# A change to a kernel

A Trainium2 kernel in Tile for eight cores. Each change is traced through the code before it is run; then its result is given, and at the end why.

## The reference

~~~python
import numpy as np
import jax
import jax.numpy as jnp
def _softmax(x, axis=-1):
    return jax.nn.softmax(x, axis=axis)
def _gelu(x):
    return jax.nn.gelu(x, approximate=True)
def _silu(x):
    return jax.nn.silu(x)
def _sigmoid(x):
    return jax.nn.sigmoid(x)
def _layernorm(x, axis=-1, eps=1e-05):
    m = jnp.mean(x, axis=axis, keepdims=True)
    v = jnp.var(x, axis=axis, keepdims=True)
    return (x - m) / jnp.sqrt(v + eps)
def _scatter_add(tgt, idx, src, axis=0):
    return tgt.at[idx].add(src)
def _segment_sum(src, seg, n):
    return jax.ops.segment_sum(src, seg, n)
kernel_name = 'mk_adj_preln_d1_adj_r2_d87f23'
def setup_float32(seed: int=0):
    np.random.seed(seed)
    _w = jnp.asarray
    def _rec_inputs():
        import jax
        import jax.numpy as jnp
        _gk = jax.random.key(0)
        x = -0.0002928 + 1 * jax.random.normal(jax.random.fold_in(_gk, 1), (4096, 512), jnp.float32)
        _a = jax.random.bernoulli(jax.random.fold_in(_gk, 2), 0.000976562, (4096, 4096))
        _a = jnp.logical_or(_a, jnp.swapaxes(_a, -1, -2))
        _a = jnp.logical_or(_a, jnp.eye(4096, dtype=bool))
        _af = _a.astype(jnp.float32)
        adj = _af
        return (x, adj)
    x, adj = _rec_inputs()
    def _L0_gnn_setup():
        import jax, jax.numpy as jnp
        import numpy as np
        import math
        SENT_DIM = 512
        N_SENT = 2048
        key = jax.random.key(0)
        ks = jax.random.split(key, 8)
        D = SENT_DIM
        s = 1.0 / math.sqrt(D)
        return {'sent_embed': jax.random.normal(ks[0], (N_SENT, D), dtype=jnp.float32), 'adj_tensor': jax.random.randint(ks[1], (N_SENT, N_SENT), 0, 2).astype(jnp.float32), 'W_q': jax.random.uniform(ks[2], (D, D), jnp.float32, -s, s), 'b_q': jax.random.uniform(ks[3], (D,), jnp.float32, -s, s), 'W_k': jax.random.uniform(ks[4], (D, D), jnp.float32, -s, s), 'b_k': jax.random.uniform(ks[5], (D,), jnp.float32, -s, s), 'W_v': jax.random.uniform(ks[6], (D, D), jnp.float32, -s, s), 'b_v': jax.random.uniform(ks[7], (D,), jnp.float32, -s, s)}
    _L0_gnn_all = _L0_gnn_setup()
    _L0_gnn_in = {k: v for k, v in _L0_gnn_all.items() if k in ('W_q', 'b_q', 'W_k', 'b_k', 'W_v', 'b_v')}
    del _L0_gnn_all
    return {'x': x, 'adj': adj, 'L0_gnn_W_q': _L0_gnn_in['W_q'], 'L0_gnn_b_q': _L0_gnn_in['b_q'], 'L0_gnn_W_k': _L0_gnn_in['W_k'], 'L0_gnn_b_k': _L0_gnn_in['b_k'], 'L0_gnn_W_v': _L0_gnn_in['W_v'], 'L0_gnn_b_v': _L0_gnn_in['b_v']}
def reference_float32(x, adj, L0_gnn_W_q, L0_gnn_b_q, L0_gnn_W_k, L0_gnn_b_k, L0_gnn_W_v, L0_gnn_b_v):
    import jax
    import jax.numpy as jnp
    def _L0_gnn_ref(sent_embed, adj_tensor, W_q, b_q, W_k, b_k, W_v, b_v):
        import jax, jax.numpy as jnp
        import numpy as np
        import math
        SENT_DIM = 512
        N_SENT = 2048
        q = sent_embed @ W_q.T + b_q
        k = sent_embed @ W_k.T + b_k
        v = sent_embed @ W_v.T + b_v
        scale = 1.0 / math.sqrt(sent_embed.shape[-1])
        z = scale * (q @ k.T)
        spare_z = z * adj_tensor
        spare_z = jnp.where(spare_z == 0.0, jnp.asarray(-10000.0, spare_z.dtype), spare_z)
        attn = jax.nn.softmax(spare_z, axis=1)
        out = attn @ v
        return jax.nn.relu(out)
    h = jnp.maximum(_layernorm(x, axis=-1), 0.0)
    x = x + _L0_gnn_ref(h, adj, L0_gnn_W_q, L0_gnn_b_q, L0_gnn_W_k, L0_gnn_b_k, L0_gnn_W_v, L0_gnn_b_v)
    return x
_drawn_inputs = setup_float32
def setup_float32(seed=0):
    import zlib
    import numpy as np
    out = dict(_drawn_inputs(seed))
    spreads = {}
    factors = {'L0_gnn_W_q': 5.579,
     'L0_gnn_b_q': 8.0,
     'L0_gnn_W_k': 5.623,
     'L0_gnn_b_k': 8.0,
     'L0_gnn_b_v': 3.31}
    for name, (base, spread) in spreads.items():
        noise = np.random.default_rng([zlib.crc32(name.encode()), seed]).standard_normal(out[name].shape)
        drawn = base * np.exp(spread * noise) if base else spread * noise
        out[name] = jnp.asarray(drawn.astype(out[name].dtype))
    for name, factor in factors.items():
        out[name] = (out[name] * factor).astype(out[name].dtype)
    return out
def setup_inputs():
    return {k: jnp.asarray(v).astype(jnp.bfloat16) for k, v in setup_float32(0).items()}
def reference(**inputs):
    out = reference_float32(**{k: v.astype(jnp.float32) for k, v in inputs.items()})
    return jax.tree.map(lambda v: v.astype(jnp.bfloat16), out)
~~~

## The kernel

This version passes the check below.

~~~python
import math
from concourse import mybir
import concourse.bass as bass
from concourse.masks import make_identity
A = mybir.AluOpType
F = mybir.ActivationFunctionType
BF = mybir.dt.bfloat16
F32 = mybir.dt.float32
G = [list(range(8))]
U = 1.0e4
def input_shard_spec():
    return {
        "x": (("core_a", "core_b", "hbm"), None),
        "adj": (("core_a", "core_b", "hbm"), None),
    }
def kernel(tc, ins, outs):
    nc = tc.nc
    P = 128
    D = 512
    x, adj = ins["x"], ins["adj"]
    Wq, Wk, Wv = ins["L0_gnn_W_q"], ins["L0_gnn_W_k"], ins["L0_gnn_W_v"]
    bq, bk, bv = ins["L0_gnn_b_q"], ins["L0_gnn_b_k"], ins["L0_gnn_b_v"]
    out = outs[0]
    psc = 1.0 / math.sqrt(D) / U
    with (
        tc.sbuf_pool(name="c", bufs=1) as cp,
        tc.sbuf_pool(name="w", bufs=2) as wp,
        tc.psum_pool(name="pz", bufs=2) as pz,
        tc.psum_pool(name="po", bufs=2) as po,
        tc.psum_pool(name="pm", bufs=2) as pm,
    ):
        xin = cp.tile([P, 4, D], BF, name="xin")
        for n in range(4):
            eng = nc.sync if n % 2 == 0 else nc.scalar
            eng.dma_start(out=xin[:, n, :], in_=x[n * P : (n + 1) * P, :])
        wk = cp.tile([P, 4, D], BF, name="wk")
        wq = cp.tile([P, 4, D], BF, name="wq")
        wv = cp.tile([P, 4, D], BF, name="wv")
        nc.scalar.dma_start(out=wq[:], in_=Wq.rearrange("(c p) d -> p c d", p=P))
        nc.sync.dma_start(out=wk[:], in_=Wk.rearrange("(c p) d -> p c d", p=P))
        bs = cp.tile([8, P], BF, name="bs")
        nc.scalar.dma_start(out=bs[0:4, :], in_=bq[:].rearrange("(c p) -> c p", p=P))
        nc.scalar.dma_start(out=bs[4:8, :], in_=bk[:].rearrange("(c p) -> c p", p=P))
        nc.sync.dma_start(out=wv[:], in_=Wv.rearrange("(c p) d -> p c d", p=P))
        bvb = cp.tile([P, D], BF, name="bvb")
        nc.scalar.dma_start(out=bvb[:], in_=bv[:].unsqueeze(0).to_broadcast([P, D]))
        adjs = []
        for q in range(4):
            a_ = cp.tile([P, 8, D], BF, name=f"adj{q}")
            nc.sync.dma_start(out=a_[:].rearrange("p r n -> p (r n)"), in_=adj[q * P : (q + 1) * P, :])
            adjs.append(a_)
        idn = cp.tile([P, P], BF, name="idn")
        make_identity(nc, idn[:])
        eps = cp.tile([P, 1], F32, name="eps")
        nc.vector.memset(eps[:], 1e-5)
        hT = cp.tile([P, 4, D], BF, name="hT")
        kT = [cp.tile([P, 8, 4, P], BF, name=f"kT{n}") for n in range(4)]
        for n in range(4):
            st = wp.tile([P, 6], F32, name="st")
            nc.vector.bn_stats(out=st[:], in_=xin[:, n, :])
            mv = wp.tile([P, 2], F32, name="mv")
            nc.vector.bn_aggr(out=mv[:], in_=st[:])
            sd = wp.tile([P, 1], F32, name="sd")
            nc.scalar.activation(out=sd[:], in_=mv[:, 1:2], func=F.Sqrt, bias=eps[:])
            rs = wp.tile([P, 1], F32, name="rs")
            nc.vector.reciprocal(out=rs[:], in_=sd[:])
            xn = wp.tile([P, D], BF, name="xn")
            nc.vector.tensor_scalar(out=xn[:], in0=xin[:, n, :], scalar1=mv[:, 0:1], scalar2=rs[:], op0=A.subtract, op1=A.mult)
            pt = pm.tile([P, 4, P], BF, name="pt", tag="pm")
            for c in range(4):
                nc.tensor.transpose(pt[:, c, :], xn[:, c * P : (c + 1) * P], idn[:])
            nc.scalar.activation(out=hT[:, :, n * P : (n + 1) * P], in_=pt[:], func=F.Relu)
        with tc.collective(replica_groups=G, shared_outs=[k[:] for k in kT], sems=4) as cc:
            for n in range(4):
                inc = cc.remote_dma_broadcast_einops(kT[n][:], hT[:, :, n * P : (n + 1) * P], remote_sem=cc.sems[n], repeat="R p c f -> S p R c f")
            for n in range(4):
                cc.wait_inc(cc.sems[n], inc, acquire=[kT[n][:]])
        bpt = pm.tile([P, 8], BF, name="bpt", tag="pm")
        nc.tensor.transpose(bpt[:], bs[:], idn[0:8, 0:8])
        bT = cp.tile([P, 8], BF, name="bT")
        nc.vector.tensor_copy(out=bT[:], in_=bpt[:])
        M = cp.tile([P, 4, D], BF, name="M")
        for dc in range(4):
            mp = pm.tile([P, D], F32, name="mp", tag="pm")
            for ec in range(4):
                nc.tensor.matmul(mp[:], wq[:, ec, dc * P : (dc + 1) * P], wk[:, ec, :], start=ec == 0, stop=ec == 3)
            nc.scalar.activation(out=M[:, dc, :], in_=mp[:], func=F.Copy)
        vp = pm.tile([P, 16], F32, name="vp", tag="pm")
        for dc in range(4):
            for ec in range(4):
                nc.tensor.matmul(vp[:, dc : dc + 1], wk[:, ec, dc * P : (dc + 1) * P], bT[:, ec : ec + 1], start=ec == 0, stop=ec == 3)
            for ec in range(4):
                nc.tensor.matmul(vp[:, 4 + dc : 5 + dc], wq[:, ec, dc * P : (dc + 1) * P], bT[:, 4 + ec : 5 + ec], start=ec == 0, stop=ec == 3)
        bqb = cp.tile([P, 4, P], BF, name="bqb")
        nc.vector.tensor_copy(out=bqb[:], in_=bT[:, 0:4].unsqueeze(2).to_broadcast([P, 4, P]))
        for ec in range(4):
            nc.tensor.matmul(vp[:, 8:9], bqb[:, ec, :], bT[:, 4 + ec : 5 + ec], start=ec == 0, stop=ec == 3)
        pb = cp.tile([P, 4], F32, name="pb")
        nc.vector.tensor_scalar(out=pb[:], in0=vp[:, 0:4], scalar1=psc, scalar2=None, op0=A.mult)
        gT = cp.tile([P, 4], BF, name="gT")
        nc.vector.tensor_copy(out=gT[:], in_=vp[:, 4:8])
        bb = cp.tile([P, 1], F32, name="bb")
        nc.vector.tensor_copy(out=bb[:], in_=vp[:, 8:9])
        pT = cp.tile([P, 4, D], BF, name="pT", tag="wq")
        for c in range(4):
            pp = pm.tile([P, D], F32, name="pp", tag="pm")
            for dc in range(4):
                nc.tensor.matmul(pp[:], M[:, dc, c * P : (c + 1) * P], hT[:, dc, :], start=dc == 0, stop=dc == 3)
            nc.scalar.activation(out=pT[:, c, :], in_=pp[:], func=F.Identity, bias=pb[:, c : c + 1], scale=psc)
        cps = pm.tile([P, 4], F32, name="cps", tag="pm")
        for q in range(4):
            for dc in range(4):
                nc.tensor.matmul(cps[:, q : q + 1], hT[:, dc, q * P : (q + 1) * P], gT[:, dc : dc + 1], start=dc == 0, stop=dc == 3)
        cq = cp.tile([P, 4], F32, name="cq")
        nc.vector.tensor_scalar(out=cq[:], in0=cps[:], scalar1=bb[:], scalar2=psc, op0=A.add, op1=A.mult)
        wvT = cp.tile([P, 4, D], BF, name="wvT", tag="wk")
        for dc in range(4):
            wpt = pm.tile([P, D], BF, name="wpt", tag="pm")
            for ec in range(4):
                nc.tensor.transpose(wpt[:, ec * P : (ec + 1) * P], wv[:, ec, dc * P : (dc + 1) * P], idn[:])
            nc.scalar.activation(out=wvT[:, dc, :], in_=wpt[:], func=F.Copy)
        vs = cp.tile([P, 4, D], BF, name="vs", tag="wv")
        vall = [cp.tile([P, 8, D], BF, name=f"va{i}") for i in range(4)]
        for u in range(2):
            for s in range(2):
                vps = pm.tile([P, D], F32, name="vps", tag="pm")
                for dc in range(4):
                    nc.tensor.matmul(vps[:], hT[:, dc, 256 * u + s : 256 * u + 256 : 2], wvT[:, dc, :], start=dc == 0, stop=dc == 3)
                nc.vector.tensor_tensor(out=vs[:, 2 * u + s, :], in0=vps[:], in1=bvb[:], op=A.add)
        with tc.collective(replica_groups=G, shared_outs=[k[:] for k in vall], sems=4) as cc:
            for n in range(4):
                inc = cc.remote_dma_broadcast_einops(vall[n][:], vs[:, n, :], remote_sem=cc.sems[n], repeat="R p f -> S p R f")
            for n in range(4):
                cc.wait_inc(cc.sems[n], inc, acquire=[vall[n][:]])
        def scores(q):
            t = wp.tile([P, 8, D], F32, name="t")
            mx = wp.tile([P, 4], F32, name="mx")
            for n in range(4):
                z = pz.tile([P, 2, 4, P], F32, name="z")
                for hf in range(2):
                    for c in range(4):
                        nc.tensor.matmul(z[:, hf, :, :], pT[:, c, q * P : (q + 1) * P], kT[n][:, 4 * hf : 4 * hf + 4, c, :], start=c == 0, stop=c == 3)
                tn = t[:, :, n * P : (n + 1) * P]
                nc.vector.scalar_tensor_tensor(out=tn, in0=z[:].rearrange("p h r n -> p (h r) n"), scalar=cq[:, q : q + 1], in1=adjs[q][:, :, n * P : (n + 1) * P], op0=A.add, op1=A.mult)
                ab = wp.tile([P, 8, P], BF, name="ab")
                nc.scalar.activation(out=ab[:], in_=tn, func=F.Abs)
                nc.scalar.activation(out=ab[:], in_=ab[:], func=F.Exp, scale=-1e30)
                nc.vector.tensor_tensor_reduce(out=tn, in0=tn, in1=ab[:], scale=1.0, scalar=-3e38, op0=A.subtract, op1=A.max, accum_out=mx[:, n : n + 1])
            nb = wp.tile([P, 1], F32, name="nb")
            nc.vector.tensor_reduce(out=nb[:], in_=mx[:], op=A.max, axis=mybir.AxisListType.X)
            nc.vector.tensor_scalar(out=nb[:], in0=nb[:], scalar1=-U, scalar2=None, op0=A.mult)
            pr = cp.tile([P, 4, 16, 64], BF, name="pr")
            tv = t[:].rearrange("p r n -> p (r n)").rearrange("p (k a j) -> p a k j", a=4, j=64)
            sm = wp.tile([P, 2], F32, name="sm")
            for hf in range(2):
                nc.scalar.activation(out=pr[:, 2 * hf : 2 * hf + 2, :, :], in_=tv[:, 2 * hf : 2 * hf + 2, :, :], func=F.Exp, bias=nb[:], scale=U, accum_out=sm[:, hf : hf + 1])
            rv = wp.tile([P, 1], F32, name="rv")
            nc.vector.tensor_tensor(out=rv[:], in0=sm[:, 0:1], in1=sm[:, 1:2], op=A.add)
            nc.vector.reciprocal(out=rv[:], in_=rv[:])
            X = cp.tile([P, 4, 16, 64], BF, name="X")
            for a in range(4):
                for b in range(4):
                    nc.sync.dma_start(out=X[32 * a : 32 * a + 32, b, :, :], in_=pr[32 * b : 32 * b + 32, a, :, :])
            PT = wp.tile([P, 16, 4, 32], F32, name="PT")
            for b in range(4):
                nc.vector.transpose(out=PT[:, :, b, :], in_=X[:, b, :, :].bitcast(F32))
            return PT, rv
        def values(q, PT, rv):
            o = po.tile([P, D], F32, name="o")
            w = PT[:].rearrange("p k b q -> p k (b q)").bitcast(BF)
            i = 0
            for us in range(4):
                u, s = us // 2, us % 2
                for r in range(8):
                    nc.tensor.matmul(o[:], w[:, 2 * r + u, s::2], vall[us][:, r, :], start=i == 0, stop=i == 31)
                    i += 1
            ob = cp.tile([P, D], F32, name="ob")
            nc.scalar.activation(out=ob[:], in_=o[:], func=F.Relu, scale=rv[:])
            og = wp.tile([P, D], BF, name="og")
            nc.vector.tensor_tensor(out=og[:], in0=ob[:], in1=xin[:, q, :], op=A.add)
            oa = cp.tile([P, 8, D], BF, name="oa")
            with tc.collective(replica_groups=G, shared_outs=[oa[:]], sems=1) as cc:
                inc = cc.remote_dma_broadcast_einops(oa[:], og[:], remote_sem=cc.sems[0], repeat="R p f -> S p R f")
                cc.wait_inc(cc.sems[0], inc, acquire=[oa[:]])
            nc.sync.dma_start(out=out.rearrange("(r n p) d -> n p r d", r=8, n=4)[q], in_=oa[:])
        res = {}
        res[0] = scores(0)
        res[1] = scores(1)
        for q in range(4):
            values(q, *res[q])
            if q + 2 < 4:
                res[q + 2] = scores(q + 2)
~~~

## The check

Each version is built for the chip and then run in the instruction-level simulator with its race detector on. The run must end, and the outputs must be finite and agree with the reference within bounds. A version can fail by a data race, a semaphore race, a deadlock, NaN or inf, wrong values, a read of memory that it has not written, or a refusal by the build. The simulator fills memory that was never written with NaN and refuses most reads of bytes that still belong to an earlier tile. Tile gives a tile its slot at its first write; tiles of one tag take their slots in the order in which the code first writes them, while other ready work may be reordered; a deadlock over slots is found when the kernel is built.

## Change 1, to the kernel above

~~~diff
--- before.py
+++ after.py
@@ -9,10 +9,8 @@
 G = [list(range(8))]
 U = 1.0e4
 def input_shard_spec():
-    return {
-        "x": (("core_a", "core_b", "hbm"), None),
-        "adj": (("core_a", "core_b", "hbm"), None),
-    }
+    ranks = ("core_a", "core_b", "hbm")
+    return {"x": (ranks, None), "adj": (ranks, None), "L0_gnn_W_k": (None, ranks)}
 def kernel(tc, ins, outs):
     nc = tc.nc
     P = 128
@@ -22,32 +20,39 @@
     bq, bk, bv = ins["L0_gnn_b_q"], ins["L0_gnn_b_k"], ins["L0_gnn_b_v"]
     out = outs[0]
     psc = 1.0 / math.sqrt(D) / U
+    def after(inst, first):
+        tc.add_manual_dep(
+            inst.ins,
+            first.ins.name,
+            mybir.DependencyInfo(mybir.DependencyClass.Sync, mybir.DependencyReason.DATA),
+            reason="DMA queue order",
+        )
     with (
         tc.sbuf_pool(name="c", bufs=1) as cp,
         tc.sbuf_pool(name="w", bufs=2) as wp,
-        tc.psum_pool(name="pz", bufs=2) as pz,
+        tc.psum_pool(name="pz", bufs=3) as pz,
         tc.psum_pool(name="po", bufs=2) as po,
-        tc.psum_pool(name="pm", bufs=2) as pm,
     ):
+        nc.scalar.preload_act_table(F.Sqrt)
         xin = cp.tile([P, 4, D], BF, name="xin")
         for n in range(4):
-            eng = nc.sync if n % 2 == 0 else nc.scalar
-            eng.dma_start(out=xin[:, n, :], in_=x[n * P : (n + 1) * P, :])
-        wk = cp.tile([P, 4, D], BF, name="wk")
+            nc.sync.dma_start(out=xin[:, n, :], in_=x[n * P : (n + 1) * P, :])
         wq = cp.tile([P, 4, D], BF, name="wq")
+        wk = cp.tile([P, 4, P], BF, name="wk")
+        bT = cp.tile([P, 8], BF, name="bT")
         wv = cp.tile([P, 4, D], BF, name="wv")
-        nc.scalar.dma_start(out=wq[:], in_=Wq.rearrange("(c p) d -> p c d", p=P))
-        nc.sync.dma_start(out=wk[:], in_=Wk.rearrange("(c p) d -> p c d", p=P))
-        bs = cp.tile([8, P], BF, name="bs")
-        nc.scalar.dma_start(out=bs[0:4, :], in_=bq[:].rearrange("(c p) -> c p", p=P))
-        nc.scalar.dma_start(out=bs[4:8, :], in_=bk[:].rearrange("(c p) -> c p", p=P))
+        nc.scalar.dma_start(out=wq[:], in_=Wq.rearrange("(p c) d -> p c d", c=4))
+        for i in range(2):
+            nc.scalar.dma_start(out=wk[:, :, 64 * i : 64 * i + 64], in_=Wk.rearrange("(p c) d -> p c d", c=4))
+        nc.scalar.dma_start(out=bT[:, 0:4], in_=bq[:].rearrange("(p c) -> p c", c=4))
+        nc.scalar.dma_start(out=bT[:, 4:8], in_=bk[:].rearrange("(p c) -> p c", c=4))
         nc.sync.dma_start(out=wv[:], in_=Wv.rearrange("(c p) d -> p c d", p=P))
         bvb = cp.tile([P, D], BF, name="bvb")
         nc.scalar.dma_start(out=bvb[:], in_=bv[:].unsqueeze(0).to_broadcast([P, D]))
-        adjs = []
-        for q in range(4):
+        adjs, adjd = [], []
+        for q in range(3):
             a_ = cp.tile([P, 8, D], BF, name=f"adj{q}")
-            nc.sync.dma_start(out=a_[:].rearrange("p r n -> p (r n)"), in_=adj[q * P : (q + 1) * P, :])
+            adjd.append(nc.sync.dma_start(out=a_[:].rearrange("p r n -> p (r n)"), in_=adj[q * P : (q + 1) * P, :]))
             adjs.append(a_)
         idn = cp.tile([P, P], BF, name="idn")
         make_identity(nc, idn[:])
@@ -55,6 +60,8 @@
         nc.vector.memset(eps[:], 1e-5)
         hT = cp.tile([P, 4, D], BF, name="hT")
         kT = [cp.tile([P, 8, 4, P], BF, name=f"kT{n}") for n in range(4)]
+        mg = cp.tile([P, 8, 258], BF, name="mg")
+        relus = []
         for n in range(4):
             st = wp.tile([P, 6], F32, name="st")
             nc.vector.bn_stats(out=st[:], in_=xin[:, n, :])
@@ -66,127 +73,174 @@
             nc.vector.reciprocal(out=rs[:], in_=sd[:])
             xn = wp.tile([P, D], BF, name="xn")
             nc.vector.tensor_scalar(out=xn[:], in0=xin[:, n, :], scalar1=mv[:, 0:1], scalar2=rs[:], op0=A.subtract, op1=A.mult)
-            pt = pm.tile([P, 4, P], BF, name="pt", tag="pm")
+            pt = pz.tile([P, 4, P], BF, name="pt", tag="z")
             for c in range(4):
                 nc.tensor.transpose(pt[:, c, :], xn[:, c * P : (c + 1) * P], idn[:])
-            nc.scalar.activation(out=hT[:, :, n * P : (n + 1) * P], in_=pt[:], func=F.Relu)
-        with tc.collective(replica_groups=G, shared_outs=[k[:] for k in kT], sems=4) as cc:
-            for n in range(4):
-                inc = cc.remote_dma_broadcast_einops(kT[n][:], hT[:, :, n * P : (n + 1) * P], remote_sem=cc.sems[n], repeat="R p c f -> S p R c f")
-            for n in range(4):
-                cc.wait_inc(cc.sems[n], inc, acquire=[kT[n][:]])
-        bpt = pm.tile([P, 8], BF, name="bpt", tag="pm")
-        nc.tensor.transpose(bpt[:], bs[:], idn[0:8, 0:8])
-        bT = cp.tile([P, 8], BF, name="bT")
-        nc.vector.tensor_copy(out=bT[:], in_=bpt[:])
-        M = cp.tile([P, 4, D], BF, name="M")
-        for dc in range(4):
-            mp = pm.tile([P, D], F32, name="mp", tag="pm")
-            for ec in range(4):
-                nc.tensor.matmul(mp[:], wq[:, ec, dc * P : (dc + 1) * P], wk[:, ec, :], start=ec == 0, stop=ec == 3)
-            nc.scalar.activation(out=M[:, dc, :], in_=mp[:], func=F.Copy)
-        vp = pm.tile([P, 16], F32, name="vp", tag="pm")
+            relus.append(nc.scalar.activation(out=hT[:, :, n * P : (n + 1) * P], in_=pt[:], func=F.Relu))
+        tc.keep_in_program_order(nc.scalar.preload_act_table(F.Exp))
+        ms = cp.tile([P, 258], BF, name="ms")
+        mp = po.tile([P, 4, 64], F32, name="mp", tag="o")
         for dc in range(4):
             for ec in range(4):
-                nc.tensor.matmul(vp[:, dc : dc + 1], wk[:, ec, dc * P : (dc + 1) * P], bT[:, ec : ec + 1], start=ec == 0, stop=ec == 3)
+                nc.tensor.matmul(mp[:, dc, :], wq[:, ec, dc * P : (dc + 1) * P], wk[:, ec, 0:64], start=ec == 0, stop=ec == 3)
+        vp = po.tile([P, 16], F32, name="vp", tag="o")
+        for ec in range(4):
+            nc.tensor.matmul(vp[:, 0:1], wk[:, ec, :], bT[:, ec : ec + 1], start=ec == 0, stop=ec == 3)
+        nc.scalar.activation(out=ms[:, 0:256], in_=mp[:].rearrange("p c d -> p (c d)"), func=F.Copy)
+        nc.vector.tensor_copy(out=ms[:, 256:257], in_=vp[:, 0:1])
+        nc.vector.tensor_tensor(out=ms[:, 257:258], in0=vp[:, 0:1], in1=ms[:, 256:257], op=A.subtract)
+        with tc.collective(replica_groups=G, shared_outs=[mg[:]] + [k[:] for k in kT], sems=5) as cc:
+            inc = cc.remote_dma_broadcast_einops(mg[:], ms[:], remote_sem=cc.sems[4], repeat="R p f -> S p R f")
+            for n in range(4):
+                inc = cc.remote_dma_broadcast_einops(kT[n][:], hT[:, :, n * P : (n + 1) * P], remote_sem=cc.sems[n], repeat="R p c f -> S p R c f")
+            cc.wait_inc(cc.sems[4], inc, acquire=[mg[:]])
+            for n in range(4):
+                cc.wait_inc(cc.sems[n], inc, acquire=[kT[n][:]])
+        after(adjd[0], relus[0])
+        after(adjd[1], relus[1])
+        after(adjd[2], relus[3])
+        wvT = cp.tile([P, 4, D], BF, name="wvT")
+        for dc in range(4):
+            wpt = pz.tile([P, D], BF, name="wpt", tag="z")
+            for ec in range(4):
+                nc.tensor.transpose(wpt[:, ec * P : (ec + 1) * P], wv[:, ec, dc * P : (dc + 1) * P], idn[:])
+            nc.vector.tensor_copy(out=wvT[:, dc, :], in_=wpt[:])
+        vs = cp.tile([P, 4, D], BF, name="vs", tag="wv")
+        vall = [cp.tile([P, 8, D], BF, name=f"va{i}") for i in range(4)]
+        for u in range(2):
+            for s in range(2):
+                vps = pz.tile([P, D], F32, name="vps", tag="z")
+                for dc in range(4):
+                    nc.tensor.matmul(vps[:], hT[:, dc, 256 * u + s : 256 * u + 256 : 2], wvT[:, dc, :], start=dc == 0, stop=dc == 3)
+                nc.vector.tensor_tensor(out=vs[:, 2 * u + s, :], in0=vps[:], in1=bvb[:], op=A.add)
+        for dc in range(4):
             for ec in range(4):
                 nc.tensor.matmul(vp[:, 4 + dc : 5 + dc], wq[:, ec, dc * P : (dc + 1) * P], bT[:, 4 + ec : 5 + ec], start=ec == 0, stop=ec == 3)
         bqb = cp.tile([P, 4, P], BF, name="bqb")
         nc.vector.tensor_copy(out=bqb[:], in_=bT[:, 0:4].unsqueeze(2).to_broadcast([P, 4, P]))
         for ec in range(4):
             nc.tensor.matmul(vp[:, 8:9], bqb[:, ec, :], bT[:, 4 + ec : 5 + ec], start=ec == 0, stop=ec == 3)
-        pb = cp.tile([P, 4], F32, name="pb")
-        nc.vector.tensor_scalar(out=pb[:], in0=vp[:, 0:4], scalar1=psc, scalar2=None, op0=A.mult)
         gT = cp.tile([P, 4], BF, name="gT")
         nc.vector.tensor_copy(out=gT[:], in_=vp[:, 4:8])
         bb = cp.tile([P, 1], F32, name="bb")
         nc.vector.tensor_copy(out=bb[:], in_=vp[:, 8:9])
-        pT = cp.tile([P, 4, D], BF, name="pT", tag="wq")
-        for c in range(4):
-            pp = pm.tile([P, D], F32, name="pp", tag="pm")
-            for dc in range(4):
-                nc.tensor.matmul(pp[:], M[:, dc, c * P : (c + 1) * P], hT[:, dc, :], start=dc == 0, stop=dc == 3)
-            nc.scalar.activation(out=pT[:, c, :], in_=pp[:], func=F.Identity, bias=pb[:, c : c + 1], scale=psc)
-        cps = pm.tile([P, 4], F32, name="cps", tag="pm")
+        cps = po.tile([P, 4], F32, name="cps", tag="o")
         for q in range(4):
             for dc in range(4):
                 nc.tensor.matmul(cps[:, q : q + 1], hT[:, dc, q * P : (q + 1) * P], gT[:, dc : dc + 1], start=dc == 0, stop=dc == 3)
         cq = cp.tile([P, 4], F32, name="cq")
         nc.vector.tensor_scalar(out=cq[:], in0=cps[:], scalar1=bb[:], scalar2=psc, op0=A.add, op1=A.mult)
-        wvT = cp.tile([P, 4, D], BF, name="wvT", tag="wk")
-        for dc in range(4):
-            wpt = pm.tile([P, D], BF, name="wpt", tag="pm")
-            for ec in range(4):
-                nc.tensor.transpose(wpt[:, ec * P : (ec + 1) * P], wv[:, ec, dc * P : (dc + 1) * P], idn[:])
-            nc.scalar.activation(out=wvT[:, dc, :], in_=wpt[:], func=F.Copy)
-        vs = cp.tile([P, 4, D], BF, name="vs", tag="wv")
-        vall = [cp.tile([P, 8, D], BF, name=f"va{i}") for i in range(4)]
-        for u in range(2):
-            for s in range(2):
-                vps = pm.tile([P, D], F32, name="vps", tag="pm")
-                for dc in range(4):
-                    nc.tensor.matmul(vps[:], hT[:, dc, 256 * u + s : 256 * u + 256 : 2], wvT[:, dc, :], start=dc == 0, stop=dc == 3)
-                nc.vector.tensor_tensor(out=vs[:, 2 * u + s, :], in0=vps[:], in1=bvb[:], op=A.add)
-        with tc.collective(replica_groups=G, shared_outs=[k[:] for k in vall], sems=4) as cc:
-            for n in range(4):
-                inc = cc.remote_dma_broadcast_einops(vall[n][:], vs[:, n, :], remote_sem=cc.sems[n], repeat="R p f -> S p R f")
-            for n in range(4):
-                cc.wait_inc(cc.sems[n], inc, acquire=[vall[n][:]])
-        def scores(q):
-            t = wp.tile([P, 8, D], F32, name="t")
-            mx = wp.tile([P, 4], F32, name="mx")
-            for n in range(4):
-                z = pz.tile([P, 2, 4, P], F32, name="z")
-                for hf in range(2):
-                    for c in range(4):
-                        nc.tensor.matmul(z[:, hf, :, :], pT[:, c, q * P : (q + 1) * P], kT[n][:, 4 * hf : 4 * hf + 4, c, :], start=c == 0, stop=c == 3)
-                tn = t[:, :, n * P : (n + 1) * P]
-                nc.vector.scalar_tensor_tensor(out=tn, in0=z[:].rearrange("p h r n -> p (h r) n"), scalar=cq[:, q : q + 1], in1=adjs[q][:, :, n * P : (n + 1) * P], op0=A.add, op1=A.mult)
-                ab = wp.tile([P, 8, P], BF, name="ab")
-                nc.scalar.activation(out=ab[:], in_=tn, func=F.Abs)
-                nc.scalar.activation(out=ab[:], in_=ab[:], func=F.Exp, scale=-1e30)
-                nc.vector.tensor_tensor_reduce(out=tn, in0=tn, in1=ab[:], scale=1.0, scalar=-3e38, op0=A.subtract, op1=A.max, accum_out=mx[:, n : n + 1])
+        pb = cp.tile([P, 4], F32, name="pb")
+        for i in range(2):
+            pi = slice(64 * i, 64 * i + 64)
+            nc.vector.tensor_tensor(out=pb[pi, :], in0=mg[pi, i::2, 256], in1=mg[pi, i::2, 257], op=A.add)
+        nc.vector.tensor_scalar(out=pb[:], in0=pb[:], scalar1=psc, scalar2=None, op0=A.mult)
+        M = mg[:, :, 0:256].rearrange("p r (c d) -> p r c d", c=4)
+        M2 = cp.tile([P, 4, D], BF, name="M2", tag="wq")
+        nc.vector.tensor_copy(out=M2[:].rearrange("p c (r d) -> p r c d", d=64), in_=M)
+        pT = cp.tile([P, 4, D], BF, name="pT")
+        for c in range(4):
+            pp = po.tile([P, D], F32, name="pp", tag="o")
+            for dc in range(4):
+                nc.tensor.matmul(pp[:], M2[:, dc, c * P : (c + 1) * P], hT[:, dc, :], start=dc == 0, stop=dc == 3)
+            nc.scalar.activation(out=pT[:, c, :], in_=pp[:], func=F.Identity, bias=pb[:, c : c + 1], scale=psc)
+        ts, mxs, pend = {}, {}, []
+        def sub(q, n, ab):
+            tn = ts[q, n]
+            nc.vector.tensor_tensor_reduce(out=tn[:], in0=tn[:], in1=ab[:], scale=1.0, scalar=-3e38, op0=A.subtract, op1=A.max, accum_out=mxs[q][:, n : n + 1])
+        def scores(q, n):
+            if n == 0 and q == 3:
+                a_ = cp.tile([P, 8, D], BF, name="adj3", tag="adj0")
+                nc.sync.dma_start(out=a_[:].rearrange("p r n -> p (r n)"), in_=adj[q * P : (q + 1) * P, :])
+                adjs.append(a_)
+            if q not in mxs:
+                mxs[q] = wp.tile([P, 4], F32, name="mx")
+            t = wp.tile([P, 8, P], F32, name="t", bufs=8)
+            ts[q, n] = t
+            z = pz.tile([P, 2, 4, P], F32, name="z")
+            for hf in range(2):
+                for c in range(4):
+                    nc.tensor.matmul(z[:, hf, :, :], pT[:, c, q * P : (q + 1) * P], kT[n][:, 4 * hf : 4 * hf + 4, c, :], start=c == 0, stop=c == 3)
+            nc.vector.scalar_tensor_tensor(out=t[:], in0=z[:].rearrange("p h r n -> p (h r) n"), scalar=cq[:, q : q + 1], in1=adjs[q][:, :, n * P : (n + 1) * P], op0=A.add, op1=A.mult)
+            ab = wp.tile([P, 8, P], BF, name="ab", bufs=3)
+            nc.scalar.activation(out=ab[:], in_=t[:], func=F.Abs)
+            nc.scalar.activation(out=ab[:], in_=ab[:], func=F.Exp, scale=-1e30)
+            pend.append((q, n, ab))
+            if len(pend) > 1:
+                sub(*pend.pop(0))
+        prs = {}
+        def probs(q):
+            while pend and pend[0][0] == q:
+                sub(*pend.pop(0))
             nb = wp.tile([P, 1], F32, name="nb")
-            nc.vector.tensor_reduce(out=nb[:], in_=mx[:], op=A.max, axis=mybir.AxisListType.X)
+            nc.vector.tensor_reduce(out=nb[:], in_=mxs[q][:], op=A.max, axis=mybir.AxisListType.X)
             nc.vector.tensor_scalar(out=nb[:], in0=nb[:], scalar1=-U, scalar2=None, op0=A.mult)
-            pr = cp.tile([P, 4, 16, 64], BF, name="pr")
-            tv = t[:].rearrange("p r n -> p (r n)").rearrange("p (k a j) -> p a k j", a=4, j=64)
-            sm = wp.tile([P, 2], F32, name="sm")
-            for hf in range(2):
-                nc.scalar.activation(out=pr[:, 2 * hf : 2 * hf + 2, :, :], in_=tv[:, 2 * hf : 2 * hf + 2, :, :], func=F.Exp, bias=nb[:], scale=U, accum_out=sm[:, hf : hf + 1])
-            rv = wp.tile([P, 1], F32, name="rv")
-            nc.vector.tensor_tensor(out=rv[:], in0=sm[:, 0:1], in1=sm[:, 1:2], op=A.add)
+            pr = cp.tile([P, 4, 8, 2, 64], BF, name="pr")
+            sm = wp.tile([P, 4], F32, name="sm")
+            X = cp.tile([P, 4, 16, 64], BF, name="X")
+            for m in range(2):
+                for v in range(2):
+                    n = 2 * v + m
+                    nc.scalar.activation(
+                        out=pr[:, 2 * m : 2 * m + 2, :, v, :].rearrange("p a r j -> p r a j"),
+                        in_=ts[q, n][:].rearrange("p r (a j) -> p r a j", j=64),
+                        func=F.Exp, bias=nb[:], scale=U, accum_out=sm[:, n : n + 1],
+                    )
+                for a in range(2 * m, 2 * m + 2):
+                    for b in range(4):
+                        eng = nc.sync if b % 2 == 0 else nc.gpsimd
+                        eng.dma_start(out=X[32 * a : 32 * a + 32, b, :, :], in_=pr[32 * b : 32 * b + 32, a, :, :, :].rearrange("p r v j -> p (r v) j"))
+            rv = wp.tile([P, 1], F32, name="rv", bufs=4)
+            nc.vector.tensor_reduce(out=rv[:], in_=sm[:], op=A.add, axis=mybir.AxisListType.X)
             nc.vector.reciprocal(out=rv[:], in_=rv[:])
-            X = cp.tile([P, 4, 16, 64], BF, name="X")
-            for a in range(4):
-                for b in range(4):
-                    nc.sync.dma_start(out=X[32 * a : 32 * a + 32, b, :, :], in_=pr[32 * b : 32 * b + 32, a, :, :])
+            prs[q] = (X, rv)
+        def turn(q):
+            X, rv = prs[q]
             PT = wp.tile([P, 16, 4, 32], F32, name="PT")
             for b in range(4):
                 nc.vector.transpose(out=PT[:, :, b, :], in_=X[:, b, :, :].bitcast(F32))
-            return PT, rv
-        def values(q, PT, rv):
-            o = po.tile([P, D], F32, name="o")
+            prs[q] = (PT, rv)
+        def values(q, parts):
+            PT, rv = prs[q]
             w = PT[:].rearrange("p k b q -> p k (b q)").bitcast(BF)
-            i = 0
-            for us in range(4):
-                u, s = us // 2, us % 2
-                for r in range(8):
-                    nc.tensor.matmul(o[:], w[:, 2 * r + u, s::2], vall[us][:, r, :], start=i == 0, stop=i == 31)
-                    i += 1
-            ob = cp.tile([P, D], F32, name="ob")
-            nc.scalar.activation(out=ob[:], in_=o[:], func=F.Relu, scale=rv[:])
-            og = wp.tile([P, D], BF, name="og")
-            nc.vector.tensor_tensor(out=og[:], in0=ob[:], in1=xin[:, q, :], op=A.add)
-            oa = cp.tile([P, 8, D], BF, name="oa")
-            with tc.collective(replica_groups=G, shared_outs=[oa[:]], sems=1) as cc:
-                inc = cc.remote_dma_broadcast_einops(oa[:], og[:], remote_sem=cc.sems[0], repeat="R p f -> S p R f")
-                cc.wait_inc(cc.sems[0], inc, acquire=[oa[:]])
-            nc.sync.dma_start(out=out.rearrange("(r n p) d -> n p r d", r=8, n=4)[q], in_=oa[:])
-        res = {}
-        res[0] = scores(0)
-        res[1] = scores(1)
-        for q in range(4):
-            values(q, *res[q])
-            if q + 2 < 4:
-                res[q + 2] = scores(q + 2)
+            for lo, hi in parts:
+                o = po.tile([P, hi - lo], F32, name="o")
+                i = 0
+                for us in range(4):
+                    u, s = us // 2, us % 2
+                    for r in range(8):
+                        nc.tensor.matmul(o[:], w[:, 2 * r + u, s::2], vall[us][:, r, lo:hi], start=i == 0, stop=i == 31)
+                        i += 1
+                ob = wp.tile([P, hi - lo], BF, name="ob")
+                nc.scalar.activation(out=ob[:], in_=o[:], func=F.Relu, scale=rv[:])
+                og = wp.tile([P, hi - lo], BF, name="og")
+                nc.vector.tensor_tensor(out=og[:], in0=ob[:], in1=xin[:, q, lo:hi], op=A.add)
+                oa = cp.tile([P, 8, hi - lo], BF, name="oa")
+                with tc.collective(replica_groups=G, shared_outs=[oa[:]], sems=1) as cc:
+                    inc = cc.remote_dma_broadcast_einops(oa[:], og[:], remote_sem=cc.sems[0], repeat="R p f -> S p R f")
+                    cc.wait_inc(cc.sems[0], inc, acquire=[oa[:]])
+                nc.sync.dma_start(out=out.rearrange("(r n p) d -> n p r d", r=8, n=4)[q][:, :, lo:hi], in_=oa[:])
+        for q, n in ((0, 0), (1, 0), (0, 1), (1, 1), (0, 2), (0, 3), (1, 2), (1, 3)):
+            scores(q, n)
+        probs(0)
+        with tc.collective(replica_groups=G, shared_outs=[k[:] for k in vall], sems=4) as cc:
+            for n in range(4):
+                inc = cc.remote_dma_broadcast_einops(vall[n][:], vs[:, n, :], remote_sem=cc.sems[n], repeat="R p f -> S p R f")
+            for n in range(4):
+                cc.wait_inc(cc.sems[n], inc, acquire=[vall[n][:]])
+        full = [(0, 512)]
+        for n in range(4):
+            scores(2, n)
+        turn(0)
+        probs(1)
+        values(0, full)
+        for n in range(4):
+            scores(3, n)
+        turn(1)
+        probs(2)
+        values(1, full)
+        turn(2)
+        probs(3)
+        values(2, full)
+        turn(3)
+        values(3, [(0, 256), (256, 384), (384, 512)])
~~~

### Trace

1. Hunks in order.
 - Spec: `L0_gnn_W_k` is column-sharded, so each core holds [512, 64].
 - `after` adds manual Sync edges.
 - `pz` goes to 3 bufs and `pm` is removed.
 - Loads: wq, wk and bT use a "(p c)" layout. wk is [P,4,128], filled twice with the 64 columns. `bs` is gone. adj0..2 are preloaded.
 - New `mg`, `ms`. PSUM tags are now only "z" and "o".
 - M is computed as a 64-column slice, gathered with kT in one collective of 5 semaphores.
 - V work moves earlier and its collective later. `M2` takes tag "wq".
 - `scores(q, n)` uses per-n `t` tiles (8 bufs), `ab` (3) and deferred `sub`. adj3 takes tag "adj0".
 - pr is [P,4,8,2,64]. Half of the X DMAs go to gpsimd.
 - `values` is split into parts; ob is bf16.

2. PSUM: a "z" tile is 2·4·128·4 = 4096 B, two banks, times 3 is 6. The largest "o" tile is 512·4 = 2048 B, one bank, times 2 is 2. The total is 8, which the Trainium skill's PSUM page gives per partition. It fits exactly.

3. SBUF, bytes per partition.
 - Pool c: xin 4096, wq/M2 4096, wk 1024, wv/vs 4096, bvb 1024, adj 24576, idn 256, hT 4096, kT 32768, mg 4128, ms 516, wvT 4096, va 32768, bqb 1024, pT 4096, pr 8192, X 8192, oa 8192. Sum 147236.
 - Pool w: xn 2048, t 32768, ab 6144, PT 16384, ob 2048, og 2048. Sum 61440.
 - Together 208676. Small tiles at 32 B each add about 800, giving about 209.5 thousand against about 208 KiB. The old version, counted the same way, is about 210.1 thousand, so usage shrank.

4. Does contraction order still match? wq row index is e = 4p+c; wk and both halves of bT use the same split. M sums over e and gT pairs wq with bT[:,4+ec]. bqb pairs bq with bk at equal (p,c). wv keeps "(c p)" but is used only with itself through transposes. Consistent.

5. Slice of M: `mp[:, dc, :]` on rank r holds M[128dc+p, 64r+d]. ms column 64dc+d carries it. M2 is written through "p c (r d) -> p r c d" from mg[p, r, 64c+d], so M2[p, c, 64r+d]. `M2[:, dc, c * P : (c + 1) * P]` is then the old M block. The four groups in mp's bank run one after another, and each is complete before the next `start`, so cleared bits lose no partial sum.

6. Bias: vp[p,0] = (WkᵀBq)[64r + p mod 64], because wk holds its columns twice. pb for c=0, partitions 0..63 takes rank 0; partitions 64..127 take rank 1; for c=3 the ranks are 6 and 7. That is d' = 128c+p. Columns 256 and 257 are a bf16 value and its remainder, added back. Both SBUF inputs start in the same quadrant (0 or 64).

7. Who writes every byte of ms? ACT writes 0:256 and the two vector lines write 256 and 257. All 258 columns are written before the broadcast. Every mg slice comes from one rank, and `acquire=[mg[:]]` precedes its readers.

8. `inc` is overwritten: the wait on `cc.sems[4]` uses the value returned by the last kT send. Would the mg send increment by a different amount? Both span 128 partitions and 8 ranks, and the skill's DMA page has each completed DMA add 16. The helper's body is left out, so this remains a residual doubt and not a finding.

9. Could `after` form a cycle? adj0's DMA waits for relu 0, adj1's for relu 1, adj2's for relu 3. The relus need xin, idn, eps and PSUM. The xin loads precede adj on nc.sync, and the other weights are on nc.scalar or ahead of adj. Nothing before a relu reads adj. Even with an in-order sync queue no cycle appears; the reverse reading of the edge has none either.

10. "o" slots: mp, vp, then cps takes mp's slot after the ACT copy. cps needs gT from vp, which is already live. The first pp takes vp's or cps's slot, both drained by gT, bb and cq. "z" slots: pt×4, wpt×4, vps×4, then z; each is drained by an instruction that waits on nothing later. wq's last reads, `vp[:, 4 + dc : 5 + dc]`, precede M2's first write, and wv's transposes precede vs.

11. `t` and `pend`: the first eight calls fill eight slots. The call (1,2) emits sub(0,3), so probs(0) finds all of q=0 reduced with only (1,3) pending. Its four Exp reads free four slots for scores(2). The call (2,0) emits sub(1,3) before probs(1). scores(3) uses the q=1 slots freed by probs(1). sub(2,3) is emitted at (3,0), before probs(2), and probs(3) itself pops (3,3). At most two `ab` are pending out of 3. mx(2) is first written after probs(0) read mx(0), and mx(3) after probs(1). No circular wait.

12. pr mapping: the old flat column is r·512 + n, with k = 2r+v and n = 256v+64a+j. The new n tile is 2v+m with a = 2m+a'. For a=3, v=1: tile 3, offset 64+j, column 448+j in both. "p r v j -> p (r v) j" restores k, and sm gets four partial sums, reduced to rv. The X reads for a = 0,1 follow both v writes of m=0.

13. X and pr have one slot each: turn(0) is written before probs(1), turn(1) before probs(2), turn(2) before probs(3). Odd-b copies on gpsimd are plain SBUF copies with no PSUM operand. Tile supplies the semaphores across both queues, so completion order on a queue is not relied upon.

14. Last values call: widths 256, 128, 128 share tags o, ob, og and oa, each sized to its largest tile. Each oa is filled by its collective and then stored to its own lo:hi. The V collective comes after probs(0) and before values(0), its first reader; vs was complete long before. adj3 reuses adj0 after scores(0,3)'s read.

15. Activation tables: Sqrt is used only in the norm loop. The Exp preload comes after; Copy, Identity, Abs and Relu are fillers, and the compiler's pass still puts loads where needed. The builder calls themselves are not printed.

16. Nothing traced fails. The riskiest new access is the gathered mg, closed by `cc.wait_inc(cc.sems[4], inc, acquire=[mg[:]])`, provided the shared `inc` holds; unseen helper calls are the remaining risk. A pass is expected.

Verdict before the run: it passes the check (chance of passing: 78 in 100).

### Result

The version passed the check.

## Why change 1 passed

A near version produced NaN or inf:

~~~text
concourse.bass_interp.WorkerFailure: Worker process crashed during simulation: 6 (exit code 1), 8 (exit code 1)
Worker 6 raised bass_rust.NonfiniteError: ms_208 has 2 nan elements, 0.006056201550387597%
(The other workers' errors are in this exception's `raised`, and on stderr.)
~~~

From that version to this one:

~~~diff
--- before.py
+++ after.py
@@ -88,5 +88,6 @@
             nc.tensor.matmul(vp[:, 0:1], wk[:, ec, :], bT[:, ec : ec + 1], start=ec == 0, stop=ec == 3)
         nc.scalar.activation(out=ms[:, 0:256], in_=mp[:].rearrange("p c d -> p (c d)"), func=F.Copy)
-        nc.scalar.activation(out=ms[:, 256:258].bitcast(F32), in_=vp[:, 0:1], func=F.Copy, scale=psc)
+        nc.vector.tensor_copy(out=ms[:, 256:257], in_=vp[:, 0:1])
+        nc.vector.tensor_tensor(out=ms[:, 257:258], in0=vp[:, 0:1], in1=ms[:, 256:257], op=A.subtract)
         with tc.collective(replica_groups=G, shared_outs=[mg[:]] + [k[:] for k in kT], sems=5) as cc:
             inc = cc.remote_dma_broadcast_einops(mg[:], ms[:], remote_sem=cc.sems[4], repeat="R p f -> S p R f")
@@ -133,5 +134,6 @@
         for i in range(2):
             pi = slice(64 * i, 64 * i + 64)
-            nc.vector.tensor_copy(out=pb[pi, :], in_=mg[:].bitcast(F32)[pi, i::2, 128])
+            nc.vector.tensor_tensor(out=pb[pi, :], in0=mg[pi, i::2, 256], in1=mg[pi, i::2, 257], op=A.add)
+        nc.vector.tensor_scalar(out=pb[:], in0=pb[:], scalar1=psc, scalar2=None, op0=A.mult)
         M = mg[:, :, 0:256].rearrange("p r (c d) -> p r c d", c=4)
         M2 = cp.tile([P, 4, D], BF, name="M2", tag="wq")
~~~

The version holds because the bias crosses the cores as numbers that are finite in the tile's own dtype. `ms` is BF. `out=ms[:, 256:257]` stores the bf16 value of `vp[:, 0:1]`, `out=ms[:, 257:258]` stores, itself rounded to bf16, what that rounding dropped, and `in0=mg[pi, i::2, 256], in1=mg[pi, i::2, 257], op=A.add` joins the two into the F32 `pb`.

The near version wrote one fp32 through `ms[:, 256:258].bitcast(F32)` and read it back through `mg[:].bitcast(F32)`. One of the two bf16 slots then holds the low 16 bits of an fp32, and any pattern there with all eight exponent bits set and a nonzero mantissa reads as a bf16 NaN.

The message fits: `ms_208 has 2 nan elements` of 128·258 = 33024 is 0.006056 %. Two is also what one bad value would give, since `wk` holds its 64 columns twice and partitions p and p+64 carry the same number. That pairing is likely; the message names no element. The simulator tests the source of a `repeat=` broadcast for NaN in the dtype of the view it is read through; the broadcast reads `ms[:]` with no bitcast, so as bf16, and the message's percentage counts the 33024 bf16 elements of `ms`. On a chip a copying broadcast and a same-width view would likely keep the fp32 bits (not run).

The trace in hindsight. Step 6 decided it: "Columns 256 and 257 are a bf16 value and its remainder, added back." The trace did not ask what raw fp32 bits in those columns would have done, so it passed the place without naming its danger.

Step 8 is false in "has each completed DMA add 16" as the basis for `inc`. In a `repeat=` push each sender adds 2 to every receiver's semaphore: 16 from eight senders, 32 for a Shared destination. Payload size does not enter, so the last kT `inc` also fits `cc.sems[4]`, and the doubt closes.

The sums 147236, 61440 and 208676 recount. Step 9 did not depend on the unprinted direction of `add_manual_dep`, since it found no cycle in either reading; the pass agrees.

To carry over. When a change packs fp32 values into a bf16 tile that is broadcast through a bf16 view, check whether each 16-bit half is finite as bf16; a bf16 value plus a bf16 remainder stays finite where a bitcast may not.
